# A change to a kernel

A Trainium2 kernel in raw Bass. Each change is traced through the code before it is run; then its result is given, and at the end why.

## The inputs

From the reference program:

~~~python
kernel_name = 'mk_macaron_d1_jaxref_r8_c2b3c5'
~~~

The reference program's inputs, by name, type and shape:

~~~text
L0_attn_x: float32 [16, 256, 128]
L0_attn_Wq: float32 [128, 128]
L0_attn_bq: float32 [128]
L0_attn_Wk: float32 [128, 128]
L0_attn_bk: float32 [128]
L0_attn_Wv: float32 [128, 128]
L0_attn_bv: float32 [128]
L0_attn_Wo: float32 [128, 128]
L0_attn_bo: float32 [128]
L0_ffn_w1_w: float32 [512, 128]
L0_ffn_w1_s: float32 [512]
L0_ffn_w2_w: float32 [512, 128]
L0_ffn_w2_s: float32 [512]
L0_ffn_h1_w: float32 [512, 512]
L0_ffn_h1_s: float32 [512]
L0_ffn_h2_w: float32 [512, 512]
L0_ffn_h2_s: float32 [512]
L0_ffn_w3_w: float32 [128, 512]
L0_ffn_w3_s: float32 [128]
~~~

## The kernel

This version passes the check below. Parts that the changes do not touch are left out, as marked.

~~~python
from contextlib import ExitStack
import concourse.bass as bass
from concourse import mybir
F32 = mybir.dt.float32
F32R = mybir.dt.float32r
I32 = mybir.dt.int32
ALU = mybir.AluOpType
ACT = mybir.ActivationFunctionType
AX = mybir.AxisListType
P = 128
BANKS = 8
TOK = 512
TT = TOK // P
HT = 4
SLOTS = 4
EPS = 1e-5
RSQRT_MAGIC = 0x5F3759DF
NEWTON = 3
HEADS, HD = 16, 8
PAIRS = HEADS // 2
SEQ = 256
SCALE = HD ** -0.5
# ... lines 23 to 29 stand in the diff
def macaron_kernel(nc, x, w_ffn, w_att, s12, sg, s3, bqk, bv, bo, eye, out):
    NT = x.shape[0] // P
    NB = NT // TT
    NP = NB // 2
    NBATCH = x.shape[0] // SEQ
# ... lines 35 to 41 stand in the diff
            return c.enter_context(nc.sbuf_tensor(name, shape, dt))
        def sem(name):
            return ctx.enter_context(nc.semaphore(name))
        bank = [ctx.enter_context(nc.psum_tensor(f"bank{i}", [P, 512], F32)) for i in range(BANKS)]
        X = sb("X", [P, NT, P])
        WH = sb("WH", [P, W_CHUNKS, 512], F32R)
        WL = sb("WL", [P, W_CHUNKS, 512], F32R)
        WA = sb("WA", [P, 4, P])
        S12 = sb("S12", [P, 2, HT])
        SG = sb("SG", [P, 2, HT])
# ... lines 52 to 55 left out
        BO = sb("BO", [1, P])
        EYE = sb("EYE", [P, P])
        ONES = sb("ONES", [P, 2 * SEQ])
# ... lines 59 to 64 left out
        half = sb("half", [P, 8], I32)
# ... lines 66 to 78 left out
        silu = sb("silu", [P, SLOTS, TOK], F32, ffn)
        full = sb("full", [P, SLOTS, TOK], F32, ffn)
# ... lines 81 to 83 left out
        yT = sb("yT", [P, 2, TOK], F32, ffn)
        ffn.close()
        att = ExitStack()
        QA, KA = [None] * 2, [None] * 2
# ... lines 88 to 101 stand in the diff
        x_in = sem("x_in")
        w_in = [sem(f"w_in{i}") for i in range(3)]
        ones_set = sem("ones_set")
        c15_set = sem("c15_set")
# ... lines 106 to 116 left out
        rstd_done = sem("rstd_done")
# ... lines 118 to 129 left out
        g_hi = sem("g_hi")
        g_lo = sem("g_lo")
        out_mm = sem("out_mm")
        y_scaled = sem("y_scaled")
# ... lines 134 to 142 stand in the diff
        k_mm = sem("k_mm")
        v_mm = sem("v_mm")
        q_hi = sem("q_hi")
        q_lo = sem("q_lo")
        k_hi = sem("k_hi")
        k_lo = sem("k_lo")
        v_set = sem("v_set")
        qk_written = sem("qk_written")
        qk_loaded = sem("qk_loaded")
        a_mm = sem("a_mm")
        max_done = sem("max_done")
        m_T = sem("m_T")
        m_hi = sem("m_hi")
        m_lo = sem("m_lo")
        m_loaded = sem("m_loaded")
        b_mm = sem("b_mm")
        exp_done = sem("exp_done")
        pv_mm = sem("pv_mm")
        o_out = sem("o_out")
# ... lines 162 to 167 left out
        att_added = sem("att_added")
        N_CONSTS = 11
        L2_LAST = HT * 2
        NORMS1 = NP + NPAIR - 1
        XN1 = NB + NPAIR
        L1_TILES = HT * 2
        HID_TILES = HT * 4
        block = ctx.enter_context(nc.Block())
# ... lines 176 to 181 stand in the diff
            eng.wait_ge(hid_mm, NP * HID_TILES - L2_LAST)
        @block.sync
        def _(sp):
            def weights(c):
                if c >= 3:
                    sp.wait_ge(w_lo, c - 2)
                sp.dma_start(raw[:, c % 3, :], w_ffn[:, c, :]).then_inc(w_in[c % 3], 16)
            def load_x(i):
                sp.dma_start(X[:, 8 * i:8 * i + 8, :], x_t[:, 8 * i:8 * i + 8, :]).then_inc(x_in, 16)
# ... lines 191 to 193 left out
            for dst, src in ((EYE[:, :], eye), (S12[:, :, :], s12), (SG[:, :, :], sg), (S3[:, :], s3),
                             (BQK[:, :], bqk), (BO[:, :], bo), (WA[:, :, :], w_att)):
                sp.dma_start(dst, src).then_inc(consts_in, 16)
            for t in range(TT):
                sp.dma_start(BV[:, t, :], bv.partition_broadcast(P)).then_inc(consts_in, 16)
            weights(2)
            for c in range(3, W_CHUNKS):
                weights(c)
# ... lines 202 to 229 stand in the diff
                    for c in range(2):
# ... lines 231 to 266 stand in the diff
            sp.wait_ge(stored, 16 * NP)
        @block.gpsimd
        def _(pool):
            pool.memset(C15[:, :], 1.5).then_inc(c15_set, 1)
            pool.memset(ONES[:, :], 1.0).then_inc(ones_set, 1)
            pool.wait_ge(c15_set, 1)
            def rsqrt_steps(n, base, width=8):
# ... lines 274 to 276 left out
                for it in range(NEWTON):
                    last = it == NEWTON - 1
                    for step in range(4):
                        if step == 0:
                            ins = pool.tensor_tensor(a, y, y, op=ALU.mult)
                        elif step == 1:
                            ins = pool.tensor_tensor(a, a, v, op=ALU.mult)
                        elif step == 2:
                            ins = pool.tensor_tensor(a, a, C15[:, 0:width], op=ALU.add)
                        else:
                            ins = pool.tensor_tensor(y, y, a, op=ALU.mult)
                        if last and step == 3:
                            ins.then_inc(rstd_done, 1)
                        else:
                            k += 1
                            ins.then_inc(newton_step, 1)
                            pool.wait_ge(newton_step, base + k)
            K = 4 * NEWTON - 1
            def norms(first, last, width):
# ... lines 296 to 308 stand in the diff
        def _(act):
# ... lines 310 to 316 stand in the diff
            def split_x(n, j):
                act.wait_ge(xT_done, n + 1)
                A.activation(x_hi[:, j, :], bank[6 + j][:, :], ACT.Copy).then_inc(xhi_done, 1)
            def layer1(n0, j, between={}):
                def hi(t):
                    act.wait_ge(h_full, n0 + t + 1)
                    A.activation(act_hi[0][:, j, t, :], silu[:, t, :], ACT.Copy).then_inc(h_hi, 1)
                for t in range(HT):
                    n = n0 + t
                    act.wait_ge(gate_mm, n + 1)
                    wait(act, h_lo, n - SLOTS + 1)
                    A.activation(silu[:, t, :], bank[t % 2][:, :], ACT.Silu,
                                 scale=S12[:, 0, t:t + 1]).then_inc(silu_done, 1)
# ... lines 330 to 334 left out
            def hidden(n0, layer, j):
                for t in range(HT):
                    n = n0 + t
                    act.wait_ge(hid_mm, n + 1)
                    act.wait_ge(g_lo, n + 1)
                    A.activation(full[:, t, :], bank[4 + t % 2][:, :], ACT.Gelu,
                                 scale=SG[:, layer, t:t + 1])
                    A.activation(act_hi[1 + layer][:, j, t, :], bank[4 + t % 2][:, :], ACT.Gelu,
                                 scale=SG[:, layer, t:t + 1]).then_inc(g_hi, 1)
            def output(n, j):
                act.wait_ge(out_mm, n + 1)
                A.activation(yT[:, j, :], bank[6 + j][:, :], ACT.Copy, scale=S3H[:, 0:1]).then_inc(y_scaled, 1)
            def x_to_sbuf(q):
                act.wait_ge(a_xT, q + 1)
# ... lines 349 to 355 stand in the diff
                A.activation(qk[:, 2, :], bank[6][:, :], ACT.Identity, bias=BQK[:, 1:2]).then_inc(k_hi, 1)
            def ffn_phase(f):
                t1, t2, nb = f * NB * HT, f * NP * HID_TILES, f * NB
                def body(i, more=True):
                    g = t2 + HID_TILES * i
# ... lines 361 to 363 left out
                    if into_att:
                        x_to_sbuf(0)
# ... lines 366 to 392 left out
                else:
                    layer1(t1, 0, {2: lambda: o_to_sbuf(NBATCH - 1)})
                    layer1(t1 + HT, 1)
                with act.Fori(0, NP - 1) as i:
                    body(i)
# ... lines 398 to 457 stand in the diff
            D = nc.vector
            D.sem_inc(g_lo, SLOTS)
            D.sem_inc(x_added, CREDIT)
            def weight_lo(c):
                dve.wait_ge(w_hi, c + 1)
                D.tensor_tensor(WL[:, c, :], raw[:, c % 3, :], WH[:, c, :].bitcast(F32), op=ALU.subtract)\
# ... lines 464 to 468 left out
            def norm_steps(n, tile0, width=8):
                def s_stats():
                    for t in range(width):
                        ins = D.bn_stats(stats[:, t, :], X[:, bass.ds(tile0 + t, 1), :])
                    ins.then_inc(stats_done, 1)
                def s_moments():
# ... lines 475 to 478 left out
                    ins.then_inc(moments_done, 1)
# ... lines 480 to 499 left out
            def low_x(n, j):
                dve.wait_ge(xhi_done, n + 1)
                D.tensor_tensor(x_lo[:, j, :], bank[6 + j][:, :], x_hi[:, j, :].bitcast(F32), op=ALU.subtract)\
                    .then_inc(xlo_done, 1)
# ... lines 504 to 533 left out
            def low_qk(q, c):
                hi, lo, b = ((q_hi, q_lo, 7), (k_hi, k_lo, 6))[c // 2]
                dve.wait_ge(hi, q + 1)
                D.scalar_tensor_tensor(out=qk[:, c + 1, :], in0=bank[b][:, :],
                                       scalar=BQK[:, c // 2:c // 2 + 1], in1=qk[:, c, :].bitcast(F32),
                                       op0=ALU.add, op1=ALU.subtract).then_inc(lo, 1)
            def set_v(q, par):
                dve.wait_ge(v_mm, q + 1)
                for t in range(TT):
                    ins = D.tensor_tensor(
                        V[par][:, t, 0:HEADS * VW].rearrange("p (h v) -> p h v", v=VW)[:, :, 0:HD],
                        bank[7][:, P * t:P * t + P].rearrange("p (h v) -> p h v", v=HD),
                        BV[:, t, :].rearrange("p (h v) -> p h v", v=HD), op=ALU.add)
                ins.then_inc(v_set, 1)
            def clear_v():
                for par in range(2):
                    D.memset(V[par][:, :, :], 0.0).then_inc(v_set, 1)
                dve.wait_ge(v_set, 2)
# ... lines 552 to 566 stand in the diff
            def norm_o(b):
                for qt in range(2):
                    dve.wait_ge(o_tok, 2 * b + qt + 1)
                    D.reciprocal(o_sum[:, qt, :], o_of(qt)[:, :, HD]).then_inc(sums_inv, 1)
            def scale_o(b):
                for qt in range(2):
                    dve.wait_ge(sums_inv, 2 * b + qt + 1)
                    D.tensor_tensor(o_nat[:, qt, :].rearrange("p (h v) -> p h v", v=HD),
                                    o_of(qt)[:, :, 0:HD],
                                    o_sum[:, qt, :].unsqueeze(2).broadcast_to([P, HEADS, HD]),
                                    op=ALU.mult).then_inc(o_norm, 1)
            def add_att(b, tile0):
                dve.wait_ge(y_mm, b + 1)
                xs = X[:, bass.ds(tile0, 2), :]
                D.tensor_tensor(xs, bank[7][:, 0:SEQ].rearrange("p (t d) -> p t d", t=2), xs, op=ALU.add)\
                    .then_inc(att_added, 1)
            def ffn_phase(f):
# ... lines 584 to 619 left out
                if f == 0:
# ... lines 621 to 632 left out
                    D.tensor_scalar(S3H[:, :], S3[:, :], 0.5, None, ALU.mult).then_inc(s3_half, 1)
# ... lines 634 to 644 left out
                    D.tensor_copy(flag[:, :], bank[4][0:1, 0:1]).then_inc(flag_set, 1)
                else:
                    b = NBATCH - 1
                    layer1(t1, 0, {0: lambda: norm_o(b), 1: lambda: scale_o(b)})
                    layer1(t1 + HT, 1, {0: lambda: add_att(b, 2 * b)})
                with dve.Fori(0, NP - 1) as i:
# ... lines 651 to 692 stand in the diff
                    steps, norm = norm_steps(norm_of(q), 4 * q, 4), (norm_of(q), 4 * q, 4)
                elif not more:
# ... lines 695 to 702 stand in the diff
                att_body(2 * n, 0)
# ... lines 704 to 709 stand in the diff
            T = nc.tensor
            T.sem_inc(pv_mm, CREDIT)
            MM = T.matmul
            def split_mm(dst, w, xs, general):
# ... lines 714 to 716 left out
                for k, (a, b) in enumerate(todo):
                    ins = MM(dst, a, b, start=k == 0, stop=k == len(todo) - 1)
# ... lines 719 to 721 left out
            def layer1(n0, nblk, j, general, between={}):
                pe.wait_ge(xlo_done, nblk + 1)
                xs = [(x_hi[:, j, :], x_lo[:, j, :])]
                for t in range(HT):
                    n = n0 + t
                    wait(pe, silu_done, n - 1)
                    split_mm(bank[t % 2][:, :], [w_of(C_W1, t)], xs, general).then_inc(gate_mm, 1)
                    wait(pe, h_full, n - 1)
# ... lines 730 to 746 left out
            def transpose_x(nx, j):
# ... lines 748 to 750 left out
                ins.then_inc(xT_done, 1)
            def transpose_y(nblk, j):
                pe.wait_ge(y_scaled, nblk + 1)
                for t in range(TT):
                    ins = T.transpose(bank[6 + j][:, P * t:P * t + P], yT[:, j, P * t:P * t + P], EYE[:, :])
                ins.then_inc(y_back, 1)
            def transpose_att(q, t0):
                pe.wait_ge(xn_done, NB + q + 1)
                for t in range(TT):
                    ins = T.transpose(bank[6][:, P * t:P * t + P], xn[:, t0 + t, :], EYE[:, :])
                ins.then_inc(a_xT, 1)
            def project_q(q):
                pe.wait_ge(a_xT_sb, q + 1)
                MM(bank[7][:, :], WA[:, 0, :], xT[:, :], start=True, stop=True).then_inc(q_mm, 1)
            def project_k(q):
                pe.wait_ge(a_xT_sb, q + 1)
                MM(bank[6][:, :], WA[:, 1, :], xT[:, :], start=True, stop=True).then_inc(k_mm, 1)
            def project_v(q):
                for t in range(TT):
                    ins = MM(bank[7][:, P * t:P * t + P], xT[:, P * t:P * t + P], WA[:, 2, :],
# ... lines 771 to 810 stand in the diff
                                          EYE[:, :])
                    ins.then_inc(o_tok, 1)
            def transpose_o(b):
                pe.wait_ge(o_norm, 2 * b + 2)
                for qt in range(2):
                    ins = T.transpose(bank[6][:, P * qt:P * qt + P], o_nat[:, qt, :], EYE[:, :])
                ins.then_inc(on_T, 1)
            def project_out(b):
                pe.wait_ge(on_T_sb, b + 1)
                for qt in range(2):
                    dst = bank[7][:, P * qt:P * qt + P]
                    MM(dst, onT[:, P * qt:P * qt + P], WA[:, 3, :], start=True, stop=False)
                    ins = MM(dst, ONES[0:1, 0:P], BO[0:1, :], start=False, stop=True)
                ins.then_inc(y_mm, 1)
            def ffn_bodies(f, general):
                t1, t2, nb, nx = f * NB * HT, f * NP * HID_TILES, f * NB, f * XN1
                def body(i, more=True):
# ... lines 828 to 851 left out
                    else:
                        if into_att:
                            pe.wait_ge(q_lo, 1)
                            project_v(0)
                            pe.wait_ge(k_lo, 1)
                        else:
                            pe.wait_ge(x_added, nb + 2 * i + CREDIT)
                        output(nb + 2 * i, 0, g + 3 * HT, general)
                        if into_att:
                            pe.wait_ge(v_set, 4 + 1)
                        output(nb + 2 * i + 1, 1, g + 4 * HT, general)
                    transpose_y(nb + 2 * i, 0)
# ... lines 864 to 870 stand in the diff
                    layer1(t1, nb, 0, general,
                           {1: tokens, 2: lambda: transpose_o(b), 3: lambda: project_out(b)})
                    layer1(t1 + HT, nb + 1, 1, general)
                    pe.wait_ge(att_added, NBATCH)
                with pe.Fori(0, NP - 1) as i:
                    body(i)
                body(NP - 1, more=False)
            def ffn_phase(f, low_weights):
                if f == 0:
# ... lines 880 to 887 left out
                    MM(bank[4][0:1, 0:1], ONES[:, 0:1], lo_max[:, W_CHUNKS:W_CHUNKS + 1],
# ... lines 889 to 891 left out
                with pe.If_ne(low_weights, 0):
                    ffn_bodies(f, True)
                with pe.Else():
# ... lines 895 to 964 stand in the diff
                att_body(2 * n, 0)
# ... lines 966 to 971 stand in the diff
    import concourse.bacc as bacc
    from concourse.bass_utils import run_bass_kernel_spmd
    g = {k.removeprefix("L0_"): np.asarray(v) for k, v in inputs.items()}
    x = g["attn_x"]
    def columns(v):
# ... lines 977 to 991 stand in the diff
    }
    arrays = {k: np.ascontiguousarray(v) for k, v in arrays.items()}
    nc = bacc.Bacc("TRN2", target_bir_lowering=False, num_devices=1)
    args = {k: nc.dram_tensor(k, v.shape, F32, kind="ExternalInput").ap() for k, v in arrays.items()}
    out = nc.dram_tensor("out", arrays["x"].shape, F32, kind="ExternalOutput").ap()
    macaron_kernel(nc, out=out, **args)
    r = run_bass_kernel_spmd(nc, [arrays], core_ids=[0])
    return r.results[0]["out"].reshape(x.shape)
~~~

## The check

Each version is built for the chip and then run in the instruction-level simulator with its race detector on. The run must end, and the outputs must be finite and agree with the reference within bounds. A version can fail by a data race, a semaphore race, a deadlock, NaN or inf, wrong values, a read of memory that it has not written, or a refusal by the build. The simulator fills memory that was never written with NaN and refuses most reads of bytes that still belong to an earlier tile. The race detector takes semaphore waits and drains, with what follows from them, as order. Queue order serves between TensorE's matmuls and transposes, except in the row-tile case below; on another engine it does not order a compute instruction's write after an earlier compute instruction's read, whatever the distance. It also counts as data races, when nothing orders them, two engines on one PSUM bank and 32-partition quadrant, reads included; two matmuls from different row tiles of one tiling mode into one bank and quadrant; and two Pool instructions in which different Q7 cores both read or both write the same 16 partitions, the cores being counted from each operand's start partition. A wait on an engine's compute instruction covers its earlier compute instructions. Most reads of SBUF or PSUM bytes last written under another tensor's name are refused, padding included.

## Change 1, to the kernel above

~~~diff
--- before.py
+++ after.py
@@ -23,7 +23,9 @@
 VW = HD + 1
 VROW = 168
 UNITS = 16
-SKEW = 4
+GROUPS = 4
+SKEW = 7
+A_BANKS = (0, 1, 5) * 4 + (0, 1, 5, 1)
 CREDIT = 2
 W_CHUNKS = 11
 C_W1, C_W2, C_H1, C_H2, C_W3 = 0, 1, 2, 6, 10
@@ -35,7 +37,7 @@
     NPAIR = NBATCH // 2
     x_t = x.rearrange("(t p) d -> p t d", p=P)
     out_t = out.rearrange("(t p) d -> p t d", p=P)
-    qk_scratch = nc.dram_tensor("qk_scratch", (2, P, 4, 2 * SEQ), F32).ap()
+    qk_scratch = nc.dram_tensor("qk_scratch", (2, 2, 2, 2, HD, PAIRS, 2 * SEQ), F32).ap()
     ctx = ExitStack()
     with ctx:
         def sb(name, shape, dt=F32, c=ctx):
@@ -88,14 +90,14 @@
         qk = sb("qk", [P, 4, 2 * SEQ], F32R, att)
         V = [sb(f"V{i}", [P, TT, VROW], F32, att) for i in range(2)]
         for i in range(2):
-            KA[i] = sb(f"KA{i}", [P, HEADS, 2 * SEQ], F32R, att)
+            KA[i] = sb(f"KA{i}", [P, PAIRS, 2 * SEQ], F32R, att)
             QA[i] = sb(f"QA{i}", [P, PAIRS, 2 * SEQ], F32R, att)
         probs = sb("probs", [P, 8, 2 * SEQ], F32, att)
         oT = sb("oT", [P, 4, SEQ], F32, att)
         o_sum = sb("o_sum", [P, 2, HEADS], F32, att)
         o_nat = sb("o_nat", [P, 2, P], F32, att)
         onT = sb("onT", [P, SEQ], F32, att)
-        neg_max = sb("neg_max", [P, 2, HEADS], F32, att)
+        neg_max = sb("neg_max", [P, 2, 2, HEADS], F32, att)
         m_parts = sb("m_parts", [HEADS, 2, SEQ], F32R, att)
         att.close()
         consts_in = sem("consts_in")
@@ -134,9 +136,7 @@
         y_back = sem("y_back")
         x_added = sem("x_added")
         stored = sem("stored")
-        k_zero = sem("k_zero")
-        pads_in = sem("pads_in")
-        qa_cleared = sem("qa_cleared")
+        pads_in = [sem(f"pads_in{i}") for i in range(2)]
         a_xT = sem("a_xT")
         a_xT_sb = sem("a_xT_sb")
         q_mm = sem("q_mm")
@@ -176,6 +176,15 @@
         def wait(eng, s, v):
             if not isinstance(v, int) or v > 0:
                 eng.wait_ge(s, v)
+        def a_unit(u):
+            return u // 8, u // 2 % GROUPS, u % 2
+        def b_unit(v):
+            return v // 4, v // 2 % 2, v % 2
+        def in_step(u, prev, own=True):
+            at = [(0, u - SKEW)] if own else []
+            if prev:
+                at.append((1, u - SKEW + UNITS))
+            return [(d, v) for d, v in at if 0 <= v < UNITS + 3]
         def norm_of(q):
             return NP + q - 1
         def l2_over(eng):
@@ -202,28 +211,29 @@
                 if c % 3 == 0:
                     load_x(c // 3)
             def pad(par):
-                sp.wait_ge(k_zero, par + 1)
                 for s in range(2):
                     row = 64 * s + 32
-                    sp.dma_start(KA[par][row:row + 2, s:HEADS:2, :].bitcast(F32),
-                                 ONES[0:2, :].unsqueeze(1).broadcast_to([2, PAIRS, 2 * SEQ])).then_inc(pads_in, 16)
-                    sp.dma_start(QA[par][row:row + 32, :, :].bitcast(F32),
-                                 KA[par][64:96, 0:HEADS:2, :].bitcast(F32)).then_inc(pads_in, 16)
+                    sp.dma_start(KA[par][row:row + 2, :, :].bitcast(F32),
+                                 ONES[0:2, :].unsqueeze(1).broadcast_to([2, PAIRS, 2 * SEQ]))\
+                      .then_inc(pads_in[par], 16)
             def write_qk(q, par):
-                for c, lo in ((0, q_lo), (2, k_lo)):
+                for w, lo in ((0, q_lo), (1, k_lo)):
                     sp.wait_ge(lo, q + 1)
-                    sp.dma_start(qk_scratch[par][:, c:c + 2, :], qk[:, c:c + 2, :].bitcast(F32))\
-                      .then_inc(qk_written, 16)
+                    for s in range(2):
+                        sp.dma_start(qk_scratch[par, w, s].rearrange("c d hp t -> (d hp) c t"),
+                                     qk[64 * s:64 * s + 64, 2 * w:2 * w + 2, :].bitcast(F32))\
+                          .then_inc(qk_written, 16)
             def load_qk(q, par):
-                sp.wait_ge(qk_written, 32 * q + 32)
-                src = qk_scratch[par].rearrange("(hp s d) c t -> s c d hp t", s=2, d=HD)
+                sp.wait_ge(qk_written, 64 * q + 64)
                 for s in range(2):
-                    for r in range(4):
-                        row = 64 * s + HD * r
-                        sp.dma_start(QA[par][row:row + HD, :, :].bitcast(F32), src[s, r % 2])\
-                          .then_inc(qk_loaded, 16)
-                        sp.dma_start(KA[par][row:row + HD, s:HEADS:2, :].bitcast(F32), src[s, 2 + r // 2])\
-                          .then_inc(qk_loaded, 16)
+                    sp.dma_start(QA[par][64 * s:64 * s + 32, :, :].bitcast(F32).rearrange("r hp t -> r (hp t)"),
+                                 qk_scratch[par, 0, s].rearrange("c d hp t -> (c d) (hp t)").unsqueeze(0)
+                                 .broadcast_to([2, 2 * HD, PAIRS * 2 * SEQ])).then_inc(qk_loaded, 16)
+                    for c in range(2):
+                        row = 64 * s + 16 * c
+                        sp.dma_start(KA[par][row:row + 16, :, :].bitcast(F32).rearrange("r hp t -> r (hp t)"),
+                                     qk_scratch[par, 1, s, c].rearrange("d hp t -> d (hp t)").unsqueeze(0)
+                                     .broadcast_to([2, HD, PAIRS * 2 * SEQ])).then_inc(qk_loaded, 16)
             def place_max(b, par, bb):
                 sp.wait_ge(m_lo, b + 1)
                 for s in range(2):
@@ -231,36 +241,29 @@
                         row = 64 * s + 32 + c
                         sp.dma_start(QA[par][row:row + 1, :, SEQ * bb:SEQ * bb + SEQ].bitcast(F32),
                                      m_parts[s:HEADS:2, c, :].bitcast(F32)).then_inc(m_loaded, 16)
+            l2_over(sp)
+            pad(0)
             write_qk(0, 0)
+            load_qk(0, 0)
             sp.wait_ge(g_lo, NP * HID_TILES + SLOTS)
-            pad(0)
-            load_qk(0, 0)
+            pad(1)
             write_qk(1, 1)
-            sp.wait_ge(out_mm, NB)
-            pad(1)
             load_qk(1, 1)
-            place_max(0, 0, 0)
-            def att_body(i, par, ahead=True, more=True):
+            def att_body(i, par, first=False, ahead=True, load=True):
+                place_max(2 * i, par, 0)
+                if not first and load:
+                    sp.wait_ge(b_mm, 2 * UNITS * i)
+                    load_qk(i + 1, 1 - par)
                 place_max(2 * i + 1, par, 1)
                 if ahead:
                     write_qk(i + 2, par)
-                if more:
-                    place_max(2 * i + 2, 1 - par, 0)
-                if ahead:
-                    sp.wait_ge(b_mm, 2 * UNITS * (i + 1))
-                    for s in range(2):
-                        row = 64 * s + 32
-                        sp.dma_start(QA[par][row:row + 2, :, :].bitcast(F32),
-                                     KA[par][row + 2:row + 4, s:HEADS:2, :].bitcast(F32))\
-                          .then_inc(qa_cleared, 16)
-                    load_qk(i + 2, par)
-            att_body(0, 0)
+            att_body(0, 0, first=True)
             att_body(1, 1)
             with sp.Fori(1, NPAIR // 2 - 1) as n:
                 att_body(2 * n, 0)
                 att_body(2 * n + 1, 1)
             att_body(NPAIR - 2, 0, ahead=False)
-            att_body(NPAIR - 1, 1, ahead=False, more=False)
+            att_body(NPAIR - 1, 1, ahead=False, load=False)
             with sp.Fori(0, NP) as i:
                 sp.wait_ge(x_added, NB + 2 * i + 2 + CREDIT)
                 sp.dma_start(out_t[:, bass.ds(8 * i, 8), :], X[:, bass.ds(8 * i, 8), :]).then_inc(stored, 16)
@@ -296,13 +299,6 @@
                 with pool.Fori(first, last) as n:
                     rsqrt_steps(n, K * n, width)
             norms(0, NP + 1, 8)
-            pool.wait_ge(rstd_done, NP + 1)
-            l2_over(pool)
-            pool.memset(KA[0][:, :, :].bitcast(F32), 0.0).then_inc(k_zero, 1)
-            pool.wait_ge(k_zero, 1)
-            pool.wait_ge(g_lo, NP * HID_TILES + SLOTS)
-            pool.memset(KA[1][:, :, :].bitcast(F32), 0.0).then_inc(k_zero, 1)
-            pool.wait_ge(k_zero, 2)
             norms(NP + 1, NORMS1, 4)
             norms(NORMS1, NORMS1 + NP, 8)
         @block.scalar
@@ -310,7 +306,6 @@
             A = nc.scalar
             A.sem_inc(g_hi, CREDIT)
             A.sem_inc(exp_done, CREDIT)
-            A.sem_inc(o_out, CREDIT)
             def weight_hi(c):
                 act.wait_ge(w_in[c % 3], 16 * (c // 3 + 1))
                 A.activation(WH[:, c, :], raw[:, c % 3, :], ACT.Copy).then_inc(w_hi, 1)
@@ -349,7 +344,7 @@
                 A.activation(xT[:, :], bank[6][:, :], ACT.Copy).then_inc(a_xT_sb, 1)
             def high_q(q):
                 act.wait_ge(q_mm, q + 1)
-                wait(act, qk_written, 32 * q)
+                wait(act, qk_written, 64 * q)
                 A.activation(qk[:, 0, :], bank[7][:, :], ACT.Identity, bias=BQK[:, 0:1]).then_inc(q_hi, 1)
             def high_k(q):
                 act.wait_ge(k_mm, q + 1)
@@ -398,60 +393,58 @@
                 body(NP - 1, more=False)
             act.wait_ge(consts_in, 16 * N_CONSTS)
             ffn_phase(0)
-            def exp_unit(b, u):
-                n = UNITS * b + u
-                act.wait_ge(b_mm, n + 1)
-                act.wait_ge(pv_mm, 4 * b + u // 4 - 2 + 1 + CREDIT)
-                A.activation(probs[:, u % 8, :], bank[2 + u % 2][:, :], ACT.Exp, scale=SCALE)\
+            def exp_unit(b, v):
+                act.wait_ge(b_mm, UNITS * b + v + 1)
+                act.wait_ge(pv_mm, GROUPS * b + v // 4 - 2 + 1 + CREDIT)
+                A.activation(probs[:, v % 8, :], bank[2 + v % 2][:, :], ACT.Exp, scale=SCALE)\
                     .then_inc(exp_done, 1)
-            def evacuate_o(b, g):
-                act.wait_ge(pv_mm, 4 * b + g + 1 + CREDIT)
-                A.activation(oT[:, g, :], bank[4 + g % 2][:, 0:SEQ], ACT.Copy).then_inc(o_out, 1)
+            def evacuate_o(b, half):
+                act.wait_ge(pv_mm, GROUPS * b + 2 * half + 2 + CREDIT)
+                A.activation(oT[:, 2 * half:2 * half + 2, :], bank[4][:, :], ACT.Copy).then_inc(o_out, 1)
             def split_max(b):
                 act.wait_ge(m_T, b + 1)
                 wait(act, m_loaded, 64 * b)
-                A.activation(m_parts[:, 0, :], bank[7][0:HEADS, 0:SEQ], ACT.Copy).then_inc(m_hi, 1)
+                A.activation(m_parts[:, 0, :], bank[6][0:HEADS, 0:SEQ], ACT.Copy).then_inc(m_hi, 1)
             def o_to_sbuf(b):
                 act.wait_ge(on_T, b + 1)
                 A.activation(onT[:, :], bank[6][:, 0:SEQ], ACT.Copy).then_inc(on_T_sb, 1)
-            def attend(b, more=True, before=True, ahead=None, last=False):
-                for u in range(UNITS + SKEW):
-                    if u == 2 and before:
-                        evacuate_o(b - 1, 3)
-                    if u == 7 and before:
+            def attend(b, prev=True, own=True, steps=UNITS, ahead=None):
+                for u in range(steps):
+                    for d, v in in_step(u, prev, own):
+                        if v < UNITS:
+                            exp_unit(b - d, v)
+                        if v == 11:
+                            evacuate_o(b - d, 0)
+                        if v == UNITS + 2:
+                            evacuate_o(b - d, 1)
+                    if u == 1 and own:
+                        split_max(b)
+                    if u == 4 and ahead is not None:
+                        x_to_sbuf(ahead)
+                    if u == 6 and ahead is not None:
+                        high_q(ahead)
+                    if u == 7 and ahead is not None:
+                        high_k(ahead)
+                    if u == SKEW + 7 and own and prev:
                         o_to_sbuf(b - 1)
-                    if u >= SKEW:
-                        v = u - SKEW
-                        exp_unit(b, v)
-                        if v >= 7 and (v - 7) % 4 == 0:
-                            evacuate_o(b, (v - 7) // 4)
-                    if ahead is not None and u == 11:
-                        x_to_sbuf(ahead)
-                    if ahead is not None and u == 13:
-                        high_q(ahead)
-                    if ahead is not None and u == 14:
-                        high_k(ahead)
-                    if last and u == 14:
-                        act.wait_ge(qk_written, 32 * NPAIR)
+                    if u == 3 and not own:
+                        act.wait_ge(qk_written, 64 * NPAIR)
                         split_x(NB, 0)
                         split_x(NB + 1, 1)
-                    if u == 18 and more:
-                        split_max(b + 1)
             x_to_sbuf(1)
             high_q(1)
             high_k(1)
-            split_max(0)
-            def att_body(i, ahead=True, more=True, first=False):
-                attend(2 * i, before=not first)
-                attend(2 * i + 1, more=more, ahead=i + 2 if ahead else None, last=not more)
+            def att_body(i, ahead=True, first=False):
+                attend(2 * i, prev=not first)
+                attend(2 * i + 1, ahead=i + 2 if ahead else None)
             att_body(0, first=True)
             att_body(1)
             with act.Fori(1, NPAIR // 2 - 1) as n:
                 att_body(2 * n)
                 att_body(2 * n + 1)
             att_body(NPAIR - 2, ahead=False)
-            att_body(NPAIR - 1, ahead=False, more=False)
-            evacuate_o(NBATCH - 1, 3)
+            att_body(NPAIR - 1, ahead=False)
+            attend(NBATCH, own=False, steps=SKEW + 3)
             ffn_phase(1)
         @block.vector
         def _(dve):
@@ -552,15 +545,15 @@
                 for par in range(2):
                     ones_of = V[par][:, :, 0:HEADS * VW].rearrange("p t (h v) -> p t h v", v=VW)
                     D.memset(ones_of[:, :, :, HD:VW], 1.0).then_inc(v_set, 1)
-            def max_unit(b, u):
+            def max_unit(b, bb, u):
                 dve.wait_ge(a_mm, UNITS * b + u + 1)
-                qt, hp = u // PAIRS, u % PAIRS
-                D.tensor_reduce(neg_max[:, qt, 2 * hp:2 * hp + 2],
-                                bank[u % 2][:, :].rearrange("p (h k) -> p h k", h=2), axis=AX.X,
+                qt, j, s = a_unit(u)
+                D.tensor_reduce(neg_max[:, bb, qt, 4 * j + s:4 * j + 4:2],
+                                bank[A_BANKS[u]][:, :].rearrange("p (h k) -> p h k", h=2), axis=AX.X,
                                 op=ALU.max, negate=True).then_inc(max_done, 1)
             def low_max(b):
                 dve.wait_ge(m_hi, b + 1)
-                D.tensor_tensor(m_parts[:, 1, :], bank[7][0:HEADS, 0:SEQ], m_parts[:, 0, :].bitcast(F32),
+                D.tensor_tensor(m_parts[:, 1, :], bank[6][0:HEADS, 0:SEQ], m_parts[:, 0, :].bitcast(F32),
                                 op=ALU.subtract).then_inc(m_lo, 1)
             def o_of(qt):
                 return bank[6 + qt][:, :].rearrange("p (h v) -> p h v", v=32)
@@ -651,42 +644,38 @@
                     body(i)
                 body(NP - 1, more=False)
             ffn_phase(0)
-            def attend(b, more=True, before=True, steps=(), norm=None, ahead=None, v_pair=None):
-                for u in range(UNITS + SKEW):
-                    if more and u < UNITS:
-                        max_unit(b + 1, u)
-                    if u == 2 and norm is not None:
+            def attend(b, bb, prev=True, prev2=True, more=True, steps=(), norm=None, ahead=None, v_pair=None):
+                for u in range(UNITS):
+                    if more:
+                        max_unit(b + 1, 1 - bb, u)
+                    if u == 1 and prev2:
+                        add_att(b - 2, 2 * b - 4)
+                    if u == 2:
+                        low_max(b)
+                    if u == 3 and norm is not None:
                         n, tile0, width = norm
                         normalise(n, tile0, 0)
                         if width > 4:
                             normalise(n, tile0 + 4, 4)
-                    if u == 4 and before:
+                    if u == 4 and v_pair is not None:
+                        set_v(*v_pair)
+                    if u == 7 and ahead is not None:
+                        low_qk(ahead, 0)
+                    if u == 8 and ahead is not None:
+                        low_qk(ahead, 2)
+                    if u >= 7:
+                        for step in steps[u - 7:u - 6]:
+                            step()
+                    if u == SKEW + 5 and prev:
                         norm_o(b - 1)
-                    if u == 5 and before:
+                    if u == SKEW + 6 and prev:
                         scale_o(b - 1)
-                    if u == 11 and before:
-                        add_att(b - 1, 2 * b - 2)
-                    if u >= 9:
-                        for step in steps[u - 9:u - 8]:
-                            step()
-                    if u == 14 and ahead is not None:
-                        low_qk(ahead, 0)
-                    if u == 15 and ahead is not None:
-                        low_qk(ahead, 2)
-                    if u == 14 and v_pair is not None:
-                        set_v(*v_pair)
-                    if u == 18 and more:
-                        low_max(b + 1)
-                if not more:
-                    low_x(NB, 0)
-                    low_x(NB + 1, 1)
             for u in range(UNITS):
-                max_unit(0, u)
+                max_unit(0, 0, u)
                 if u == 5:
                     low_qk(1, 0)
                 if u == 6:
                     low_qk(1, 2)
-            low_max(0)
             def att_body(i, par, ahead=True, more=True, first=False):
                 if ahead:
                     q = i + 2
@@ -695,8 +684,9 @@
                     steps, norm = norm_steps(NORMS1, 0), (NORMS1, 0, 8)
                 else:
                     steps, norm = (), None
-                attend(2 * i, before=not first, steps=steps, v_pair=(i + 1, 1 - par) if more else None)
-                attend(2 * i + 1, more=more, norm=norm, ahead=i + 2 if ahead else None)
+                attend(2 * i, 0, prev=not first, prev2=not first, steps=steps)
+                attend(2 * i + 1, 1, prev2=not first, more=more, norm=norm, ahead=i + 2 if ahead else None,
+                       v_pair=(i + 1, 1 - par) if more else None)
             att_body(0, 0, first=True)
             att_body(1, 1)
             with dve.Fori(1, NPAIR // 2 - 1) as n:
@@ -704,6 +694,9 @@
                 att_body(2 * n + 1, 1)
             att_body(NPAIR - 2, 0, ahead=False)
             att_body(NPAIR - 1, 1, ahead=False, more=False)
+            add_att(NBATCH - 2, 2 * NBATCH - 4)
+            low_x(NB, 0)
+            low_x(NB + 1, 1)
             ffn_phase(1)
         @block.tensor
         def _(pe):
@@ -771,40 +764,43 @@
                              start=True, stop=True)
                 ins.then_inc(v_mm, 1)
             def max_scores(b, par, bb, u):
-                qt, hp = u // PAIRS, u % PAIRS
-                wait(pe, max_done, UNITS * b + u - 1)
-                for s in range(2):
-                    ins = MM(bank[u % 2][:, SEQ * s:SEQ * s + SEQ],
-                             QA[par][:, hp, SEQ * bb + P * qt:SEQ * bb + P * qt + P],
-                             KA[par][:, 2 * hp + s, SEQ * bb:SEQ * bb + SEQ], start=True, stop=True)
+                qt, j, s = a_unit(u)
+                ahead = next(d for d in range(1, UNITS) if A_BANKS[u - d] == A_BANKS[u])
+                wait(pe, max_done, UNITS * b + u - ahead + 1)
+                rows = slice(64 * s, 64 * s + 32)
+                for i in range(2):
+                    ins = MM(bank[A_BANKS[u]][:, SEQ * i:SEQ * i + SEQ],
+                             QA[par][rows, 2 * j + i, SEQ * bb + P * qt:SEQ * bb + P * qt + P],
+                             KA[par][rows, 2 * j + i, SEQ * bb:SEQ * bb + SEQ], start=True, stop=True)
                 ins.then_inc(a_mm, 1)
-            def scores(b, par, bb, u):
-                hp, kt = u // 2, u % 2
-                pe.wait_ge(exp_done, UNITS * b + u - 1 + CREDIT)
-                for s in range(2):
-                    ins = MM(bank[2 + u % 2][:, SEQ * s:SEQ * s + SEQ],
-                             KA[par][:, 2 * hp + s, SEQ * bb + P * kt:SEQ * bb + P * kt + P],
-                             QA[par][:, hp, SEQ * bb:SEQ * bb + SEQ], start=True, stop=True)
+            def scores(b, par, bb, v):
+                j, kt, s = b_unit(v)
+                pe.wait_ge(exp_done, UNITS * b + v - 1 + CREDIT)
+                rows = slice(64 * s, 64 * s + 34)
+                for i in range(2):
+                    ins = MM(bank[2 + v % 2][:, SEQ * i:SEQ * i + SEQ],
+                             KA[par][rows, 2 * j + i, SEQ * bb + P * kt:SEQ * bb + P * kt + P],
+                             QA[par][rows, 2 * j + i, SEQ * bb:SEQ * bb + SEQ], start=True, stop=True)
                 ins.then_inc(b_mm, 1)
-            def weigh(b, par, bb, g):
-                pe.wait_ge(exp_done, UNITS * b + 4 * g + 4 + CREDIT)
-                pe.wait_ge(o_out, 4 * b + g - 1 + CREDIT)
-                for kt in range(2):
-                    for h in range(4):
-                        col = VW * (4 * g + h)
-                        slot = (4 * g + 2 * (h // 2) + kt) % 8
-                        ins = MM(bank[4 + g % 2][32 * h:32 * h + 32, 0:SEQ],
-                                 V[par][:, 2 * bb + kt, col:col + 32],
-                                 probs[:, slot, SEQ * (h % 2):SEQ * (h % 2) + SEQ],
-                                 start=kt == 0, stop=kt == 1, tile_position=(0, 32 * h))
-                ins.then_inc(pv_mm, 1)
-            def max_rows(b):
+            def weigh(b, par, bb, g, kt):
+                pe.wait_ge(exp_done, UNITS * b + 4 * g + 2 * kt + 2 + CREDIT)
+                if kt == 0 and g % 2 == 0:
+                    wait(pe, o_out, 2 * b + g // 2)
+                for h in range(4):
+                    col = VW * (4 * g + h)
+                    ins = MM(bank[4][32 * h:32 * h + 32, SEQ * (g % 2):SEQ * (g % 2) + SEQ],
+                             V[par][:, 2 * bb + kt, col:col + 32],
+                             probs[:, (4 * g + 2 * kt + h % 2) % 8, SEQ * (h // 2):SEQ * (h // 2) + SEQ],
+                             start=kt == 0, stop=kt == 1, tile_position=(0, 32 * h))
+                if kt == 1:
+                    ins.then_inc(pv_mm, 1)
+            def max_rows(b, bb):
                 pe.wait_ge(max_done, UNITS * b + UNITS)
                 for qt in range(2):
-                    ins = T.transpose(bank[7][0:HEADS, P * qt:P * qt + P], neg_max[:, qt, :], EYE[:, :])
+                    ins = T.transpose(bank[6][0:HEADS, P * qt:P * qt + P], neg_max[:, bb, qt, :], EYE[:, :])
                 ins.then_inc(m_T, 1)
             def tokens_of_o(b):
-                pe.wait_ge(o_out, 4 * b + 4 + CREDIT)
+                pe.wait_ge(o_out, 2 * b + 2)
                 for qt in range(2):
                     for g in range(4):
                         ins = T.transpose(bank[6 + qt][:, P * g:P * g + P], oT[:, g, P * qt:P * qt + P],
@@ -864,7 +860,6 @@
                     transpose_y(nb + 2 * i + 1, 1)
                 if f == 1:
                     b = NBATCH - 1
-                    weigh(b, 1, 1, 3)
                     def tokens():
                         pe.wait_ge(xlo_done, NB + 2)
                         tokens_of_o(b)
@@ -895,70 +890,71 @@
                     ffn_bodies(f, False)
             low_weights = T.alloc_register("low_weights")
             ffn_phase(0, low_weights)
-            def attend(b, pair, par, bb, more=True, before=True, ahead=None, v_pair=None):
+            def attend(b, pair, par, bb, prev=True, prev2=True, own=True, more=True, steps=UNITS,
+                       ahead=None, v_pair=None):
                 npar, nbb = (par, 1) if bb == 0 else (1 - par, 0)
+                ppar, pbb = (par, 0) if bb == 1 else (1 - par, 1)
                 if more and nbb == 0:
-                    pe.wait_ge(pads_in, 64 * (npar + 1))
-                    pe.wait_ge(qk_loaded, 256 * (pair + 2))
-                    if not (isinstance(pair, int) and pair == 0):
-                        pe.wait_ge(qa_cleared, 32 * pair)
-                for u in range(UNITS + SKEW):
-                    if more and u < UNITS:
+                    pe.wait_ge(pads_in[npar], 32)
+                    pe.wait_ge(qk_loaded, 96 * (pair + 2))
+                for u in range(steps):
+                    if more:
                         max_scores(b + 1, npar, nbb, u)
-                    if u == 1 and before:
-                        weigh(b - 1, *((1 - par, 1) if bb == 0 else (par, 0)), 3)
-                    if u == 3 and before:
-                        pe.wait_ge(m_lo, b + 1)
-                        tokens_of_o(b - 1)
-                    if u == 6 and before:
-                        transpose_o(b - 1)
-                    if u == 9 and before:
-                        project_out(b - 1)
-                    if u == 10 and ahead is not None:
-                        transpose_att(ahead, 0)
-                    if u == 12 and ahead is not None:
-                        pe.wait_ge(att_added, b)
-                        project_q(ahead)
-                    if u == 13 and ahead is not None:
-                        project_k(ahead)
-                    if u == 13 and v_pair is not None:
-                        if before:
-                            pe.wait_ge(att_added, b)
-                        project_v(v_pair)
-                    if u == 12 and not more:
-                        pe.wait_ge(att_added, b)
+                    for d, v in in_step(u, prev, own):
+                        at = (b - d, par, bb) if d == 0 else (b - d, ppar, pbb)
+                        if d == 0 and v == 0:
+                            pe.wait_ge(m_loaded, 64 * (b + 1))
+                        if v < UNITS:
+                            scores(*at, v)
+                        if v >= 4 and v % 4 == 0:
+                            weigh(*at, v // 4 - 1, 0)
+                        if v >= 6 and v % 4 == 2:
+                            weigh(*at, v // 4 - 1, 1)
+                    if u == 0 and prev2:
+                        project_out(b - 2)
+                    if u == 1 and own:
+                        if not prev2:
+                            pe.wait_ge(m_lo, b) if prev else pe.wait_ge(k_lo, 2)
+                        max_rows(b, bb)
+                    if u == 2 and not own:
+                        pe.wait_ge(att_added, b - 1)
                         transpose_x(XN1, 0)
                         transpose_x(XN1 + 1, 1)
-                    if u == SKEW:
-                        pe.wait_ge(m_loaded, 64 * (b + 1))
-                    if u >= SKEW:
-                        v = u - SKEW
-                        scores(b, par, bb, v)
-                        if v >= 5 and (v - 5) % 4 == 0:
-                            weigh(b, par, bb, (v - 5) // 4)
-                    if u == UNITS + 1 and more:
-                        if v_pair is not None:
-                            pe.wait_ge(v_set, 4 + v_pair + 1)
-                        elif ahead is not None:
-                            pe.wait_ge(q_lo, ahead + 1)
+                    if u == 4 and ahead is not None:
+                        pe.wait_ge(m_lo, b + 1)
+                        transpose_att(ahead, 0)
+                    if u == 3 and v_pair is not None:
+                        pe.wait_ge(att_added, b - 1) if prev2 else pe.wait_ge(q_lo, 2)
+                        project_v(v_pair)
+                    if u == 6 and ahead is not None:
+                        pe.wait_ge(v_set, 4 + v_pair + 1)
+                        project_q(ahead)
+                    if u == 7 and ahead is not None:
+                        project_k(ahead)
+                    if u == SKEW + 4 and own and prev:
+                        if ahead is not None:
+                            pe.wait_ge(k_lo, ahead + 1)
                         else:
-                            pe.wait_ge(att_added, b)
-                        max_rows(b + 1)
+                            pe.wait_ge(m_lo, b + 1)
+                            if v_pair is not None:
+                                pe.wait_ge(v_set, 4 + v_pair + 1)
+                        tokens_of_o(b - 1)
+                    if u == SKEW + 7 and own and prev:
+                        transpose_o(b - 1)
             pe.wait_ge(x_added, NB + CREDIT)
             transpose_att(1, 4)
-            pe.wait_ge(pads_in, 64)
-            pe.wait_ge(qk_loaded, 256)
+            pe.wait_ge(pads_in[0], 32)
+            pe.wait_ge(qk_loaded, 96)
             for u in range(UNITS):
                 max_scores(0, 0, 0, u)
                 if u == 2:
                     project_q(1)
                 if u == 3:
                     project_k(1)
-            pe.wait_ge(q_lo, 2)
-            max_rows(0)
             def att_body(i, par, ahead=True, more=True, first=False):
-                attend(2 * i, i, par, 0, before=not first, v_pair=i + 1 if more else None)
-                attend(2 * i + 1, i, par, 1, more=more, ahead=i + 2 if ahead else None)
+                attend(2 * i, i, par, 0, prev=not first, prev2=not first)
+                attend(2 * i + 1, i, par, 1, prev2=not first, more=more, ahead=i + 2 if ahead else None,
+                       v_pair=i + 1 if more else None)
             att_body(0, 0, first=True)
             att_body(1, 1)
             with pe.Fori(1, NPAIR // 2 - 1) as n:
@@ -966,6 +962,7 @@
                 att_body(2 * n + 1, 1)
             att_body(NPAIR - 2, 0, ahead=False)
             att_body(NPAIR - 1, 1, ahead=False, more=False)
+            attend(NBATCH, NPAIR, 0, 0, own=False, more=False, steps=SKEW + 3)
             ffn_phase(1, low_weights)
 def kernel(**inputs):
     import numpy as np
@@ -977,15 +974,18 @@
         return v.reshape(-1, P).T
     def k_major(w):
         return w.T.reshape(-1, P, w.shape[0]).transpose(1, 0, 2)
+    def by_pair(v):
+        return np.moveaxis(v.reshape(*v.shape[:-1], PAIRS, 2, HD), -3, -1).reshape(v.shape)
     ffn = [k_major(g[n]).reshape(P, -1, 512) for n in ("ffn_w1_w", "ffn_w2_w", "ffn_h1_w", "ffn_h2_w", "ffn_w3_w")]
     arrays = {
         "x": x.reshape(-1, P),
         "w_ffn": np.concatenate(ffn, axis=1),
-        "w_att": np.stack([g["attn_" + n].T for n in ("Wq", "Wk", "Wv", "Wo")], axis=1),
+        "w_att": np.stack([by_pair(g["attn_" + n].T) for n in ("Wq", "Wk")]
+                          + [g["attn_" + n].T for n in ("Wv", "Wo")], axis=1),
         "s12": np.stack([columns(g["ffn_w1_s"]), columns(g["ffn_w2_s"])], axis=1),
         "sg": np.stack([columns(g["ffn_h1_s"]), columns(g["ffn_h2_s"])], axis=1),
         "s3": columns(g["ffn_w3_s"]),
-        "bqk": np.stack([g["attn_bq"], g["attn_bk"]], axis=1),
+        "bqk": np.stack([by_pair(g["attn_bq"]), by_pair(g["attn_bk"])], axis=1),
         "bv": g["attn_bv"],
         "bo": g["attn_bo"].reshape(1, P),
         "eye": np.eye(P, dtype=np.float32),
~~~

### Trace

1. Inventory, in diff order.
- Constants: `GROUPS`, `SKEW = 7`, `A_BANKS` over banks 0, 1, 5.
- `qk_scratch` becomes (2,2,2,2,8,8,512). `KA` halves to 8 pairs, so later `att` buffers move down. `neg_max` gains a `bb` axis.
- `k_zero` and `qa_cleared` go; `pads_in` becomes two semaphores.
- Helpers `a_unit`, `b_unit`, `in_step` arrive.
- SP: new pads, writes, loads and body order. Pool: memsets and their waits go.
- ACT, DVE and PE: `attend` is rescheduled; O uses bank 4 only, the max transpose bank 6. An extra `attend(NBATCH, own=False)` appears.
- Host: `by_pair` permutes Wq, Wk and both biases.

2. Host layout. `by_pair` orders columns (s, d, hp), so partition = 64s + 8d + hp. `write_qk` reads rows 64s..64s+63 as (d hp), which matches. `load_qk` gives QA rows hi, lo, hi, lo (8 each) and KA rows hi, hi, lo, lo. All four products appear once. Broadcast sources and destinations hold 32·4096 and 16·4096 elements per side. Unequal ranks on a DMA already occur in `place_max`.

3. Are unwritten rows read? `max_scores` reads rows 64s..+31, all loaded. `scores` reads 34 rows: KA rows 32 and 33 come from `pad`, QA rows 32 and 33 from `place_max` under `m_loaded`. Rows past 34 were what the memset served, and no printed matmul reads them now.

4. Overlay. `qk` takes 8192 B and `V` 5376 B. Old KA0 spanned 13568–46336; new KA0+QA0 spans exactly that. Its old guard was `l2_over`, now issued on SP before `pad(0)`. New KA1+QA1 spans 46336–79104, formerly QA0 and the first half of KA1, both after the `g_lo` wait; `pad(1)` keeps it. `probs` and `oT` move down 32 KiB, and the `ffn` list is partly left out. In the first phase their writers follow PE attention work after `x_added`. On return, ACT's `silu` writes need `gate_mm`, later on PE than the last `weigh`. `oT`, `o_nat` and `onT` stay live in the second `layer1`. Old `QA1` needed `out_mm` at NB while everything below needed only `g_lo`, which suggests that output-layer operands lie there. The later bodies wait `att_added, NBATCH`. The exact overlap with buffers written in `layer1` is not printed.

5. Counts. `write_qk` adds 4·16 = 64, waits are 64q+64 and 64q. `load_qk` adds 6·16 = 96, PE waits 96(pair+2). `pad` adds 32 per parity. Could two loads share a count? Load i+2 needs `b_mm ≥ 32(i+1)`, reached only after PE has passed the wait for load i+1. In the prologue load 1 needs `k_lo` 2, which follows `project_k(1)`, after PE's wait for 96. `place_max` adds 64; batch b+1's needs `m_lo` b+2, after PE passed `64*(b+1)`.

6. Scratch and QA reuse. `write_qk(i+2)` follows `m_lo ≥ 2i+2`, hence PE's wait for load i. `load_qk(i+1)` follows `b_mm ≥ 32i`, all scores through batch 2i-1. `place_max(2i+1)` fills the other column half from the one `scores(2i)` reads.

7. A banks. u=0 reuses bank 0 from u=12 (distance 4), u=1 reuses bank 1 from 15 (2), u=2 reuses bank 5 from 14 (4), u=15 reuses 13 (2). The wait `u-ahead+1` equals the prior user's count. So different 32-row tiles never meet in a bank without a DVE completion between. `scores` keeps s=0 in bank 2 and s=1 in bank 3, with `exp_done` between reuses.

8. Bank 4. g is issued at v=4g+4 (kt 0) and 4g+6 (kt 1). g=0 closes at v=6 before g=1 opens at 8, so the later start clears bits only of a finished group. g=2 at v=12 waits `o_out` 2b+1, from ACT at v=11, which needs g=1 at v=10. Next batch g=0 (u=11) waits `o_out` 2b, posted at u=9. Slots `4g+2kt+h%2` and columns `h//2` match heads 4g+2i+s. `exp_unit` v=0 needs group 4b-2, the last user of slots 0–3.

9. The step windows: own v=u-7; previous v=u+9, ending at 18 with u=9. `steps=SKEW+3` gives 0..9, so the last group and evacuation are included.

10. Banks 6 and 7, batch b.
- u=0 `project_out(b-2)` waits `on_T_sb`, freeing bank 6 for `max_rows` at u=1.
- `add_att` at DVE u=1 frees bank 7; `project_v` waits `att_added, b-1`.
- `transpose_att` waits `m_lo`; `project_q` waits `v_set` 4+v_pair+1; `project_k` waits `a_xT_sb`.
- `tokens_of_o` at u=11 waits `k_lo`, or on even batches `m_lo b+1`. DVE issues `low_max` after `add_att`, and a wait covers earlier instructions, so bank 7 is free too.
- Batches 0 and 1: `k_lo` 2, then `m_lo` 1, and `q_lo` 2 for `project_v(1)`.
- End: `att_added` NBATCH-1 precedes `transpose_x`.

11. Deadlock, odd b=2i+1: SP runs `place_max(2i)`, load i+1, `place_max(2i+1)`, write i+2. The load needs scores ending at u=6 of `attend(2i)`, before PE's wait at the start of `attend(2i+1)`. Write i+2 needs low parts at DVE u=7 and 8, the second of which needs `m_loaded` for the same batch, issued earlier. No cycle. The last load is at i=NPAIR-2.

12. Other reuse. `neg_max[1-bb]` is overwritten only after `a_mm` issued later than `max_rows(b-1)`. `set_v` at odd u=4 follows `v_mm`, past the last `weigh` on that V at even u=9. `oT` is rewritten in `attend(b+1)` u=2, after `tokens_of_o(b-1)` at u=11 of `attend(b)`. Pool's removed waits guarded the memsets; `rsqrt_steps` opening lines are left out.

13. DVE steps now have u=7..15, nine places against eleven. The length of `norm_steps` is left out. The final norm reads tiles 0–7, batches 0–3; `add_att` reaches 2i-2 at i=NPAIR-1, which needs NPAIR ≥ 4, as the parity loop shape suggests.

14. Operand rules. `evacuate_o` pairs a [P,2,256] output with a [P,512] bank, equal counts, contiguous, 2 KiB in one bank. The Trainium skill does not say whether a builder wants equal ranks. Row starts 0 and 64 are legal tile rows. The `att` list shrinks by about 32 KiB.

15. Weighing. No printed line yields a certain fault. The riskiest new access is the early DMA into `QA[0]` over FFN memory, closed by `l2_over(sp)` over the same old span. Residual risks are the moved `oT` overlay, the nine-step window and the rank mismatch. The forecast is a pass.

Verdict before the run: it passes the check (chance of passing: 79 in 100).

### Result

The version passed the check.

## Why change 1 passed

A near version failed with a semaphore race:

~~~text
SemaphoreRace: PE (I-5341) waits for semaphore $138 pads_in >= 32, which can be met by SP (I-87) (incremented it to 16), SP (I-88) (incremented it to 32) and also by SP (I-103) (incremented it to 48), SP (I-104) (incremented it to 64): on hardware the wait may pass after either.
~~~

From that version to this one (the hunks that bear on the fault; 11 others are left out):

~~~diff
--- before.py
+++ after.py
@@ -137,5 +137,5 @@
         x_added = sem("x_added")
         stored = sem("stored")
-        pads_in = sem("pads_in")
+        pads_in = [sem(f"pads_in{i}") for i in range(2)]
         a_xT = sem("a_xT")
         a_xT_sb = sem("a_xT_sb")
@@ -216,5 +216,5 @@
                     sp.dma_start(KA[par][row:row + 2, :, :].bitcast(F32),
                                  ONES[0:2, :].unsqueeze(1).broadcast_to([2, PAIRS, 2 * SEQ]))\
-                      .then_inc(pads_in, 16)
+                      .then_inc(pads_in[par], 16)
             def write_qk(q, par):
                 for w, lo in ((0, q_lo), (1, k_lo)):
@@ -896,5 +896,5 @@
                 ppar, pbb = (par, 0) if bb == 1 else (1 - par, 1)
                 if more and nbb == 0:
-                    pe.wait_ge(pads_in, 32 * (npar + 1))
+                    pe.wait_ge(pads_in[npar], 32)
                     pe.wait_ge(qk_loaded, 96 * (pair + 2))
                 for u in range(steps):
@@ -945,5 +944,5 @@
             pe.wait_ge(x_added, NB + CREDIT)
             transpose_att(1, 4)
-            pe.wait_ge(pads_in, 32)
+            pe.wait_ge(pads_in[0], 32)
             pe.wait_ge(qk_loaded, 96)
             for u in range(UNITS):
~~~

The place most easily broken is the pad count. PE's prologue waits for both parity-0 pad DMAs to have landed, and SP now issues `pad(1)` before `write_qk(1, 1)`, so nothing makes it follow PE's wait. `pads_in = [sem(f"pads_in{i}") for i in range(2)]`, `.then_inc(pads_in[par], 16)` and `pe.wait_ge(pads_in[0], 32)` keep it right: only the two DMAs of one parity can bring that semaphore to 32.

The near version used one `pads_in`. The message names I-87 and I-88 (to 16, 32) and I-103 and I-104 (to 48, 64). By count these are `pad(0)` and `pad(1)`, both able to meet PE's `>= 32`.

The deciding rule is in the message, and the Trainium skill's DMA page agrees: with two DMAs in flight on one semaphore, the later one's early completions can fill the count before the earlier data has landed. The chip case was not run.

The older kernel also shared `pads_in`, waiting for 64 and 128. There `write_qk(1, 1)` stood before `pad(1)`. Its `sp.wait_ge(lo, q + 1)` needs `low_qk(1, ...)`, which follows `project_q(1)` and `project_k(1)`, both issued after PE's `pe.wait_ge(pads_in, 64)`. The reordering removed that order, and the split semaphore replaces it.

The trace in hindsight. The forecast was right. Step 5 came closest: it recounts 64, 96 and 32 correctly and shows why `qk_loaded` and `m_loaded` may share counts. For the pads it gives only "`pad` adds 32 per parity", and never asks what orders `pad(1)` after PE's first wait, the risk the near version met. Step 10's "or on even batches `m_lo b+1`" is false as a limit: the `else` branch also serves the odd batches of the last two pairs, where `ahead` is None. Its conclusion stands. Step 3's "Rows past 34 were what the memset served" is too narrow: the old matmuls contracted over all 128 rows, and each head of `KA` was loaded in only one 64-row half, so the memset also supplied zeros for the other head's half, rows 0 to 33 included. The new row slices leave that half out, so step 3's conclusion stands too. Steps 4, 12 and 13 rested partly on left-out lines. The pass settles for the checker the `oT` overlay, the nine-step window and the rank mismatch in `evacuate_o`.

To carry over. When DMA issues are reordered on a queue, check for each shared completion semaphore whether a later DMA's increments are still ordered after the wait on the earlier ones, or after the increments that the wait counts; if neither, restoring that order or giving each group its own semaphore is a cure.
